# A change to a kernel

A Trainium2 kernel in Tile. Each change is traced through the code before it is run; then its result is given, and at the end why.

## The inputs

From the reference program:

~~~python
kernel_name = 'mk_gnn_resnorm_d1_gnn_r8_2c994b'
~~~

The reference program's inputs, by name, type and shape:

~~~text
x: float32 [6250, 64]
src: int32 [206250]
dst: int32 [206250]
edge_attr_64: float32 [206250, 64]
L0_gnn_u: float32 [1, 16]
L0_gnn_W1a: float32 [128, 128]
L0_gnn_b1a: float32 [128]
L0_gnn_W1b: float32 [64, 128]
L0_gnn_b1b: float32 [64]
L0_gnn_W2a: float32 [128, 128]
L0_gnn_b2a: float32 [128]
L0_gnn_W2b: float32 [64, 128]
L0_gnn_b2b: float32 [64]
L0_gnn_Wr: float32 [64, 128]
L0_gnn_br: float32 [64]
~~~

## The kernel

This version passes the check below. Parts that the changes do not touch are left out, as marked.

~~~python
import math
from contextlib import ExitStack
import concourse.bass as bass
import concourse.tile as tile
from concourse import mybir
from concourse._compat import with_exitstack
from concourse.masks import make_identity
F32 = mybir.dt.float32
F32R = mybir.dt.float32r
BF16 = mybir.dt.bfloat16
I32 = mybir.dt.int32
U16 = mybir.dt.uint16
# ... lines 13 to 15 left out
DRAM = bass.MemoryType.DRAM
P = 128
EPS = 1e-5
GRP = 52
SUB = 4
RUNS = 4
RED = 8
# ... lines 23 to 41 left out
):
    nc = tc.nc
    N, D = x.shape
    H = w1aT.shape[1]
    E = src.shape[0]
    NT = E // P
    NB = N // P + 1
    assert E % P == 0 and N % P != 0 and 2 * D == P and H == P
    NS = -(-(NT + NB) // (RUNS * RED)) * RUNS * RED
    RUN = NS // RUNS
    NPAD = NS - NT
    W = D + 2
    const = ctx.enter_context(tc.tile_pool(name="const", bufs=1))
    dram = ctx.enter_context(tc.tile_pool(name="dram", bufs=1, space=DRAM))
    rows = dram.tile([P * NS, W], F32, name="rows")
    sums = dram.tile([P * NS, D + 1], F32, name="sums")
# ... lines 58 to 71 left out
    before = const.tile([P, P], F32, name="before")
    nc.vector.tensor_scalar(before, diff_i, 0.0, None, op0=ALU.is_gt)
# ... lines 74 to 81 left out
    padrow = const.tile([P, W], F32, name="padrow")
    nc.vector.memset(padrow, 0.0)
    nc.vector.memset(padrow[:, D + 1 : D + 2], -1.0)
    eps = const.tile([P, 1], F32, name="eps")
    nc.vector.memset(eps, EPS)
    def load(ap, name):
        t = const.tile(list(ap.shape), F32, name=name)
        nc.scalar.dma_start(t, ap)
        return t
    def column(ap, name):
        t = const.tile([ap.shape[0], 1], F32, name=name)
        nc.scalar.dma_start(t, ap.rearrange("(p o) -> p o", o=1))
        return t
    def row(ap, name):
        t = const.tile([P, ap.shape[0]], F32, name=name)
        nc.scalar.dma_start(t, bass.AP(tensor=ap.tensor, offset=ap.offset, ap=[[0, P], [1, ap.shape[0]]]))
# ... lines 98 to 105 left out
    assert NT % GRP == 0 and GRP % SUB == 0
# ... lines 107 to 137 left out
    with tc.tile_pool(name="sort", bufs=1) as sp, tc.tile_pool(name="sort_ps", bufs=1, space=PSUM) as spp:
# ... lines 139 to 174 left out
        nc.vector.scalar_tensor_tensor(pads, tiles, float(P), total, op0=ALU.mult, op1=ALU.subtract)
# ... lines 176 to 190 left out
        for r in range(RUNS - 1):
            end = float((r + 1) * RUN - 1)
# ... lines 193 to 203 left out
    with (
        tc.tile_pool(name="slot", bufs=2) as slp,
        tc.tile_pool(name="slot1", bufs=1) as slp1,
        tc.tile_pool(name="orow", bufs=2) as op,
        tc.tile_pool(name="ew", bufs=3) as ew,
        tc.tile_pool(name="eps", bufs=2, space=PSUM) as eps_p,
    ):
# ... lines 211 to 213 left out
        def slots(c0, c1):
            n = c1 - c0
# ... lines 216 to 218 left out
            for b in range(NB):
                mask = slp.tile([P, n], U16, name="mask", padded_shape=[P, CH * GRP])
                nc.vector.tensor_scalar(mask, hi[:, c0:c1], float(b), None, op0=ALU.is_equal)
# ... lines 222 to 233 left out
            to_rows(rowidx[:, c0:c1], slot_i, n, slp1)
        def scatter(idx, data):
            s = nc.gpsimd.indirect_dma_start(
                out=rows,
# ... lines 238 to 243 left out
        def edges(g):
            msg = msgs.pop(g)
            orow = op.tile([P, GRP, W], F32, name="orow")
            nc.scalar.copy(orow[:, :, D:], aux[:, g * GRP : (g + 1) * GRP, :])
            for k0 in range(0, GRP, SUB):
# ... lines 249 to 260 left out
                nc.vector.tensor_add(
                    orow[:, k0 : k0 + SUB, :D], p2, b1b_t[:, None, :].to_broadcast([P, SUB, D])
# ... lines 263 to 280 left out
        for j in range(NPAD):
            scatter(padidx[:, j : j + 1], padrow)
# ... lines 283 to 285 left out
    np_ = ctx.enter_context(tc.tile_pool(name="node", bufs=1))
# ... lines 287 to 292 left out
    rows_v = rows.rearrange("(p r t) f -> p r t f", p=P, r=RUNS)
    sums_v = sums.rearrange("(p r t) f -> p r t f", p=P, r=RUNS)
    with (
        tc.tile_pool(name="rd", bufs=3) as rp,
        tc.tile_pool(name="rd_ps", bufs=6, space=PSUM) as rpp,
    ):
        was = None
        for t0 in range(0, RUN, RED):
            rt = rp.tile([P, RUNS, RED, W], F32, name="rt")
            nc.sync.dma_start(rt, rows_v[:, :, t0 : t0 + RED, :])
            oh = rp.tile([P, RUNS, RED, P], F32, name="oh")
            nc.vector.tensor_tensor(
                oh.rearrange("p r t n -> p (r t) n"),
                iota[:, None, :].to_broadcast([P, RUNS * RED, P]),
                rt.rearrange("p r t f -> p (r t) f")[:, :, D + 1 :].to_broadcast([P, RUNS * RED, P]),
# ... lines 308 to 310 left out
            for j in range(RED):
                ps = rpp.tile([P, RUNS, D + 1], F32, name="sum_ps")
                for r in range(RUNS):
                    nc.tensor.matmul(ps[:, r, :], oh[:, r, j, :], rt[:, r, j, : D + 1], start=True, stop=True)
                if was is None:
                    nc.vector.tensor_copy(acc[:, :, j, :], ps)
                else:
                    for r in range(RUNS):
                        t = r * RUN + t0 + j
# ... lines 320 to 326 left out
    with (
        tc.tile_pool(name="node1", bufs=1) as n1,
        tc.tile_pool(name="nw", bufs=3) as nw,
        tc.tile_pool(name="nw_ps", bufs=2, space=PSUM) as nps,
    ):
# ... lines 332 to 338 left out
        for r in range(RUNS - 1):
            part = n1.tile([P, NB, D + 1], F32, name="part")
            nc.vector.tensor_tensor(
                part,
                ends_at[:, r : r + 1, :].to_broadcast([P, NB, D + 1]),
                cross[:, r, :, None].to_broadcast([P, NB, D + 1]),
# ... lines 345 to 348 left out
        nc.vector.tensor_add(xb, zin[:, :, :D], br_t[:, None, :].to_broadcast([P, NB, D]))
# ... lines 350 to 352 left out
        for b0 in range(0, NB, SUB):
# ... lines 354 to 357 left out
            nc.vector.tensor_tensor(
                zin[:, bs, D:], agg[:, bs, :D], rc[:, bs, None].to_broadcast([P, n, D]), op=ALU.mult
# ... lines 360 to 379 left out
            st = nw.tile([P, SUB, 6], F32, name="st")
            for j in range(n):
                nc.vector.bn_stats(st[:, j, :], y[:, b0 + j, :])
                nc.vector.bn_aggr(mv[:, b0 + j, :], st[:, j, :])
# ... lines 384 to 386 left out
        for b in range(NB):
            nc.vector.tensor_scalar(
                y[:, b, :], y[:, b, :], mv[:, b, 0:1], rstd[:, b : b + 1], op0=ALU.subtract, op1=ALU.mult
            )
        nc.sync.dma_start(out[: NF * P].rearrange("(b p) f -> p b f", p=P), y[:, :NF, :])
        nc.sync.dma_start(out[NF * P :], y[:REM, NF, :])
NG = 13
WIN = 60
STEP = 43
EPOCHS = (114, 8, 2)
# ... lines 397 to 403 stand in the diff
SUMS, TILES = 3, 12
SEG = 9
PRE, AHEAD_FROM, EVERY = 9, 10, 2
RATES = {0: 55, 2: 18, 3: 10}
RING = 8
ROWS, EDGES, READS = 4, 4, 9
SPREAD = 4.8
EARLY = 30
# ... lines 412 to 420 stand in the diff
SORTED = 512
PACED = range(PRE, 123)
SIDES, ENATS, CHUNK = 2, 2, 2
ON_ACT = 1
NODES = 8
BANK = 512
def order_of(ngr):
    return [i * STEP % ngr for i in range(ngr)]
@with_exitstack
def fast_path(
# ... lines 431 to 453 left out
):
    nc = tc.nc
    D, N = xT.shape
    H = w1aT.shape[1]
    NT = srcT.shape[1]
    E = NT * P
    NB = N // P + 1
    NGR = NT // NG
    REM = N - (NB - 1) * P
    NE = len(EPOCHS)
    W = H + 2
    BLK = NG
    HALF = -(-NB // 2)
    COLS = BLK + 1
    T = COLS + 1
    FIXED = NB * SLOTS
    MAIN = WHOLE * SLOTS
    MID = FIXED - MAIN
    JT = JOINS * JOIN
    assert MAIN == RUN * (P - 2) and JOINS * MID == P - 2 and FIXED + SPARE <= SORTED and JOINS * SPARE == P
    WIDE = D + WIN
    order = order_of(NGR)
    assert NT % NG == 0 and NGR == sum(EPOCHS) and HEAD % BLK == 0 and sorted(order) == list(range(NGR))
    class Epoch:
        pass
    class Step:
        def __init__(self, epoch, at, lo, hi, last=False):
            self.epoch, self.at, self.lo, self.hi, self.last = epoch, at, lo, hi, last
    def joined(k):
        if not JOIN_FROM <= k < JOIN_TO:
            return 0
        return JOINS
# ... lines 486 to 491 left out
    def past_slots(nodes):
        mean = JOIN * P * nodes * (1 / N - 1 / E)
        at, first, second = math.exp(-mean), 0.0, 0.0
        for i in range(8 * SLOTS):
            more = max(0, i - SLOTS)
            first, second = first + more * at, second + more * more * at
            at *= mean / (i + 1)
        return first, second - first * first
    join_at = [sum(joined(j) for j in range(k)) for k in range(NGR + 1)]
    NJOIN = join_at[-1]
    def by_bin(of_bin, of_rest):
        return [of_bin] * (NB - 1) + [of_rest]
# ... lines 504 to 514 left out
    def own_of(b, nodes, k, lo, hi_):
        g = order[k]
        return max(
            0, min((g + hi_ / BLK) * N / NGR, b * P + nodes) - max((g + lo / BLK) * N / NGR, b * P)
        )
    epochs, at_blk = [], 0
    for e, n in enumerate(EPOCHS):
# ... lines 522 to 534 left out
        ep_.low = by_bin(low_of(0, n, ep_.first), low_of(NB - 1, n, ep_.first))
        ep_.steps, lo = [], by_bin(0, 0)
        for t in FULL[e]:
            at = next(k for k in range(n) if low_of(0, k, ep_.first) >= t)
            hi_ = by_bin(t, low_of(NB - 1, at, ep_.first))
            ep_.steps.append(Step(ep_, ep_.first + at, lo, hi_))
            lo = hi_
        assert all(a <= b for a, b in zip(lo, ep_.low))
        ep_.full = [*ep_.steps]
        if e == 0:
            mid = [(a + c) // 2 for a, c in zip(lo, ep_.cap)]
            ep_.steps.append(Step(ep_, ep_.end, lo, mid, True))
            lo = mid
        ep_.steps.append(Step(ep_, ep_.end, lo, ep_.cap, True))
        epochs.append(ep_)
    steps = [st for ep_ in epochs for st in ep_.steps]
# ... lines 551 to 562 stand in the diff
    const = ctx.enter_context(tc.tile_pool(name="fconst", bufs=1))
    dram = ctx.enter_context(tc.tile_pool(name="fdram", bufs=1, space=DRAM))
# ... lines 565 to 572 stand in the diff
    xrs = dram.tile([P, NB, D], F32, name="xrs")
    by_edge = ctx.enter_context(ExitStack())
    ep = by_edge.enter_context(tc.tile_pool(name="fedge", bufs=1))
    base_i = const.tile([1, NGR], I32, name="base_i")
    nc.sync.dma_start(base_i, first.rearrange("(o g) -> o g", o=1))
    rt_all = ep.tile([P, READS, RD * W], F32, name="rt")
    rts = [rt_all[:, i, :].rearrange("p (t f) -> p t f", f=W) for i in range(READS)]
    def lent(i, n):
        return rt_all.rearrange("p i f -> p (i f)")[:, i : i + n]
    src_i = lent(0, NT).bitcast(I32)
    nc.sync.dma_start(src_i[:, :HEAD], srcT[:, :HEAD])
    near_i = const.tile([P, NEAR], I32, name="near_i")
    nc.sync.dma_start(near_i[D:WIDE, :], first[:NEAR].rearrange("(o g) -> o g", o=1).to_broadcast([WIN, NEAR]))
    def load(ap, name):
        t = const.tile(list(ap.shape), F32, name=name)
        nc.sync.dma_start(t, ap)
        return t
    def column(ap, name):
        t = const.tile([ap.shape[0], 1], F32, name=name)
        nc.sync.dma_start(t, ap.rearrange("(p o) -> p o", o=1))
        return t
    w1x_t = const.tile([D + 1, H], F32, name="w1x_t")
# ... lines 595 to 597 left out
    mvs = const.tile([P, MV, W + 1], F32, name="mv")
    nc.vector.memset(mvs, 0.0)
    nc.scalar.dma_start(mvs[:D, :, :H], w1aT[D:, None, :].to_broadcast([D, MV, H]))
# ... lines 601 to 622 left out
    lo, hi = lohi[:, 0], lohi[:, 1]
    rowidx = ep.tile([P, RING * COLS], I32, name="rowidx")
    def bins(c0, c1):
        tmp_i = lent(NT, NT)[:, c0:c1].bitcast(I32)
        blks = slice(c0 // BLK, c1 // BLK)
        of = tmp_i.rearrange("p (k t) -> p k t", t=BLK)
        nc.vector.tensor_scalar(tmp_i, src_i[:, c0:c1], 7, None, op0=ALU.arith_shift_right)
        nc.vector.tensor_copy(hi[:, blks, :BLK], of)
        nc.vector.tensor_scalar(tmp_i, src_i[:, c0:c1], P - 1, None, op0=ALU.bitwise_and)
        nc.scalar.copy(lo[:, blks, :BLK], of)
    ident = const.tile([P, P], F32, name="ident")
    make_identity(nc, ident)
    nc.vector.tensor_copy(mvs[:, :, H:], ident[:, None, WIDE : WIDE + 3].to_broadcast([P, MV, 3]))
    nc.vector.tensor_tensor(mvs[:, :, W], mvs[:, :, W], mvs[:, :, H], op=ALU.add)
    padrow = const.tile([P, PADT * W], F32, name="padrow")
    nc.gpsimd.memset(padrow, 0.0)
    eps = const.tile([P, 1], F32, name="eps")
    nc.gpsimd.memset(eps, EPS)
    part = const.tile([P, NB, H + 1], F32, name="part")
    with (
        tc.tile_pool(name="orow", bufs=1) as op,
        tc.tile_pool(name="oh", bufs=3) as ohp,
        tc.tile_pool(name="slotp", bufs=1, space=PSUM) as slpp,
        tc.tile_pool(name="hps", bufs=1, space=PSUM) as hpp,
    ):
        class Places:
            def __init__(self, n):
                self.free = [hpp.tile([P, BANK], F32, name=f"h_ps{i}") for i in range(n)]
            def tile(self, shape, dtype, name, hold=False):
                place = self.free.pop(0)
                if not hold:
                    self.free.append(place)
                if len(shape) == 2:
                    return place[:, : shape[1]]
                return place[:, : shape[1] * shape[2]].rearrange("p (a b) -> p a b", b=shape[2])
            def kept(self, shape):
                return self.free[0], self.tile(shape, F32, "h_ps", hold=True)
        hp = Places(5)
        by_slot = ctx.enter_context(ExitStack())
        rp = by_slot.enter_context(tc.tile_pool(name="rhs", bufs=1))
        slp = by_slot.enter_context(tc.tile_pool(name="slot", bufs=2))
        slp1 = by_slot.enter_context(tc.tile_pool(name="slot1", bufs=1))
        slm = by_slot.enter_context(tc.tile_pool(name="joinp", bufs=4))
        orows = [op.tile([P, BLK, W], F32, name=f"orow{i}") for i in range(ROWS)]
        for r in orows:
            nc.gpsimd.memset(r[:, :, H], 1.0)
        sorts = [op.tile([P, JOINS * RUN + 1, W], F32, name=f"sorted{i}") for i in range(2)]
        overs = [op.tile([P, W + 1], F32, name=f"over{i}") for i in range(OVERS)]
# ... lines 671 to 673 left out
        class Top:
# ... lines 675 to 677 left out
            def tile(self, shape, dtype, name):
                return self.pool.tile(shape, dtype, name=name)
        def join_top():
# ... lines 681 to 685 left out
            t.rjs = [t.tile([P, JOINS * (FIXED + SPARE)], F32, f"rj{i}") for i in range(2)]
# ... lines 687 to 693 left out
        def last_top():
            top.held.close()
            t = Top("late")
            t.x = [t.tile([P, SUMS * P], F32, f"x_late{i}") for i in range(NODES)]
            t.xr = [t.tile([P, SUMS, D], F32, f"xr{i}") for i in range(NODES)]
# ... lines 699 to 714 left out
        def load_x(c):
            b0 = c * TILES
            n = min(TILES, NB - b0)
            have = min(N, (b0 + n) * P) - b0 * P
            x_of[c] = ohp.tile([P, TILES, P], F32, name="oh")
            x = x_of[c].rearrange("p b q -> p (b q)")
            if have < n * P:
                nc.vector.memset(x[:D, have : n * P], 0.0)
            nc.sync.dma_start(x_of[c][D : D + 1, :n, :], ones[:1, None, :].to_broadcast([1, n, P]))
            nc.sync.dma_start(x[:D, :have], xT[:, b0 * P : b0 * P + have])
        def load_nodes(i):
            if i < len(last_groups):
                b0, nb = bins_in(last_groups[i])
                nc.sync.dma_start(top.x[i % NODES][:, : nb * P], nqs[:, b0 * P : (b0 + nb) * P])
                nc.sync.dma_start(top.xr[i % NODES][:, :nb, :], xrs[:, b0 : b0 + nb, :])
        dst_j = lent(NT + HEAD, NGR * JT).bitcast(I32)
        base_j = lent(NT + HEAD + NGR * JT, NGR).bitcast(I32)
        assert HEAD + NGR * (JT + 1) <= NT
        def load_places():
            nc.sync.dma_start(dst_j, dstJ)
            nc.sync.dma_start(base_j, first.rearrange("(o g) -> o g", o=1).to_broadcast([P, NGR]))
        def joined_places():
            at_j = hp.tile([P, NGR], F32, name="h_ps")
            nc.vector.tensor_scalar(at_j, base_j, float(N - WIN), None, op0=ALU.min)
            nc.vector.tensor_tensor(
                rel_j, dst_j.rearrange("p (k t) -> p k t", t=JT), at_j[:, :, None].to_broadcast([P, NGR, JT]),
                op=ALU.subtract,
            )
# ... lines 743 to 750 left out
        def y_rows(c):
            b_hi = min(NB, (c + 1) * TILES)
            for b0 in range(c * TILES, b_hi, SUB):
                n = min(SUB, b_hi - b0)
                ps = hp.tile([P, SUB, H], F32, name="h_ps")
                for j in range(n):
                    b = b0 + j
                    nc.tensor.matmul(
                        ps[:, j, :], x_of[c][: D + 1, b - c * TILES, :], w1x_t, start=True, stop=True
                    )
                nc.scalar.copy(part[:, b0 : b0 + n, :H], ps[:, :n, :])
                if b0 + n == NB or (b0 + n) % (4 * SUB) == 0:
                    c0 = b0 // (4 * SUB) * (4 * SUB)
                    nc.scalar.dma_start(yv[:, c0 : b0 + n, :], part[:, c0 : b0 + n, :H])
        steady = slpp.tile([P, 512], F32, name="ramp")
        ramp = steady[:, : P // 2].bitcast(BF16)
# ... lines 767 to 796 left out
        state = {"rt": 0, "bad": 3}
# ... lines 798 to 802 left out
        assert RAMP + 2 + HALF * T + JT + NEAR + HALF <= BANK
        NQB = 2 * HALF
        assert NB == NQB - 1
# ... lines 806 to 813 left out
        NBAD = 15 + 5 * NE + 2 * sum(map(len, FULL))
        bad = const.tile([P, NBAD], F32, name="bad")
        nc.vector.memset(bad, 0.0)
        codes = [const.tile([P, SORTED], F32, name=f"codes{i}") for i in range(JOINS)]
        def join_consts():
            for i, c in enumerate(codes):
                mid, main, past_ = c[:, :MID], c[:, MID : FIXED], c[:, FIXED : FIXED + SPARE]
                if i > 0:
                    past_, main, mid = c[:, :SPARE], c[:, SPARE : SPARE + MAIN], c[:, SPARE + MAIN : FIXED + SPARE]
                nc.vector.memset(c[:, FIXED + SPARE :], -1.0)
                main = main.rearrange("p (r a b) -> p a r b", a=PARTS, r=RUN)
                mid = mid.rearrange("p (a b r) -> p a r b", a=PARTS, r=RUN)
                for a in range(PARTS):
                    for of, b0, n in ((main, 0, WHOLE), (mid, WHOLE, NB - WHOLE)):
                        for r in range(RUN):
                            nc.vector.tensor_scalar(
                                of[:, a, r], ramp[:, b0 : b0 + n], 64.0, BIG + a * RUN + r, op0=ALU.mult, op1=ALU.add
                            )
                nc.vector.tensor_scalar(past_, ramp[:, :SPARE], 2.0, 2 * BIG, op0=ALU.mult, op1=ALU.add)
        def wrong(tot, tiles, sign, pool):
            for b0, b1 in ((0, NB - 1), (NB - 1, NB)):
                assert len(set(tiles[b0:b1])) == 1
# ... lines 836 to 842 left out
        for ep_ in epochs:
            ep_.room = const.tile([P, NB], F32, name=f"room{ep_.name}{ep_.first}")
            runs = [b for b in range(NB) if b == 0 or ep_.cap[b] != ep_.cap[b - 1]]
            for b0, b1 in zip(runs, [*runs[1:], NB]):
# ... lines 847 to 854 left out
        def tiles_of(lo, hi_):
            t0 = lo
            while t0 < hi_:
                n = -(-(hi_ - t0) // -(-(hi_ - t0) // RD))
# ... lines 859 to 861 left out
        def bins_of(k):
            ep_ = epoch_of[k]
            j0, n = JOIN * joined(k), counted(k)
            oh = ohs.pop(k)
# ... lines 866 to 869 left out
            by_bin = oh.rearrange("p (b t) -> p b t", t=t)
            if j0:
                g = joined(k)
                joh = johs[k] = slp.tile([P, JOIN, g, NQB], BF16, name="joh", padded_shape=[P, JOIN, JOINS, NQB])
                nc.vector.tensor_tensor(
                    joh,
                    ramp[:, None, None, :NQB].to_broadcast([P, JOIN, g, NQB]),
                    hi[:, k, :j0].rearrange("p (j t) -> p t j", t=JOIN)[:, :, :, None].to_broadcast([P, JOIN, g, NQB]),
                    op=ALU.is_equal,
                )
            nc.vector.tensor_tensor(
                by_bin[:, :, 1:],
                bin_ramp[:, :, None].to_broadcast([P, 2 * HALF, n]),
                hi[:, k : k + 1, j0 : j0 + n].to_broadcast([P, 2 * HALF, n]),
                op=ALU.is_equal,
            )
            nc.vector.tensor_tensor_scan(had, on[:, : 2 * HALF * t], oh, 0.0, op0=ALU.mult, op1=ALU.add)
            oh, had = (v.rearrange("p (b t) -> p b t", t=t) for v in (oh, had))
            hads[k] = had
            return oh, had
        johs = {}
        ohs = {}
        def carried(k):
            t = counted(k) + 1
            oh = ohs[k] = slp.tile([P, 2 * HALF * t], BF16, name="bins", padded_shape=[P, 2 * HALF * T])
            by_bin = oh.rearrange("p (b t) -> p b t", t=t)
            if k == epoch_of[k].first:
                nc.vector.memset(by_bin[:, :, 0], 0.0)
            elif k < JOIN_FROM:
                nc.vector.tensor_tensor(
                    by_bin[:, :, 0], hads[k - 1][:, :, BLK], ramp[:, 1:2].to_broadcast([P, 2 * HALF]), op=ALU.mult
                )
            else:
                nc.scalar.copy(by_bin[:, :, 0], hads[k - 1][:, :, counted(k - 1)])
# ... lines 904 to 910 left out
        def counts_of(k, oh, had):
            for i, v in enumerate(places(k)):
                b = slice(i * v.shape[1], (i + 1) * v.shape[1])
                nc.tensor.matmul(v, less_ones, had[:, b, :], start=True, stop=False)
                nc.tensor.matmul(v[:, :, : counted(k)], less_before, oh[:, b, 1:], start=False, stop=True)
        def join_ranks(k):
            g = joined(k)
            v, oh = ranks(k), johs[k]
            nc.tensor.matmul(v, before_w, oh, start=True, stop=False)
            for t in range(1, JOIN):
                nc.tensor.matmul(v[:, t:], one_w, oh[:, : JOIN - t], start=False, stop=t == JOIN - 1)
# ... lines 922 to 924 left out
        def join_places(k):
# ... lines 926 to 928 left out
            at = slm.tile([P, JT], F32, name="z_at")[:, :n]
            nc.vector.tensor_reduce(at.rearrange("p (j t) -> p j t", t=JOIN), v, axis=mybir.AxisListType.X, op=ALU.max)
            more = slm.tile([P, JOIN, JOINS], BF16, name="z_more")
            nc.vector.tensor_scalar(
                more.rearrange("p t j -> p j t"), at.rearrange("p (j t) -> p j t", t=JOIN), BIG + SLOTS - 0.5, 2.0,
                op0=ALU.is_gt, op1=ALU.mult,
            )
            nc.vector.scalar_tensor_tensor(at, hi[:, k, :n], 64.0, at, op0=ALU.mult, op1=ALU.add)
            placed[k] = at, more
# ... lines 938 to 943 left out
        def join_at_slots(k):
            g = joined(k)
            n = JOIN * g
            at, _ = placed.pop(k)
            z = z_acts[k] = slm.tile([P, JT], F32, name="z_act")[:, :n]
            nc.vector.tensor_tensor(
                z.rearrange("p (j t) -> p j t", t=JOIN), past(k).rearrange("p t j -> p j t"),
                at.rearrange("p (j t) -> p j t", t=JOIN), op=ALU.max,
# ... lines 952 to 955 left out
        def slots(k):
            ep_ = epoch_of[k]
            at = (k - ep_.first) % SEG
            first_at = ep_.trash + ep_.stride - 1 - BIG
            if at == 0:
# ... lines 961 to 965 left out
            if over(k):
                nc.vector.tensor_scalar(
                    state["bin"][:, at, BLK:], hi[:, k, BLK:], float(ep_.stride), first_at, op0=ALU.mult, op1=ALU.add
# ... lines 969 to 983 left out
            nc.vector.scalar_tensor_tensor(
                rowidx[:, k % RING * COLS + j0 :][:, :n], row[:, 0], BIG - max(ep_.stride, ep_.trash) + 1,
                state["bin"][:, at, j0 : j0 + n], op0=ALU.max, op1=ALU.add,
            )
            if k + 1 == EARLY:
# ... lines 989 to 991 left out
            for st in ep_.full:
                if k + 1 == st.at:
                    full = slp1.tile([P, 2 * HALF], F32, name="full")
                    by_now(full)
                    wrong(full, st.hi, ALU.is_lt, slp)
# ... lines 997 to 1005 left out
        def marks(k, i):
            m = top.marks[(join_at[k] + i) % MARKS]
            z = z_ps[:, i * JOIN : (i + 1) * JOIN]
            n = JOIN - ON_ACT
            nc.vector.tensor_tensor(
                m[:, :n, :], codes[i][:, None, :].to_broadcast([P, n, SORTED]),
                z[:, :n, None].to_broadcast([P, n, SORTED]), op=ALU.is_equal,
# ... lines 1013 to 1016 left out
        def side(k, part_of):
# ... lines 1018 to 1022 left out
            elif part_of == 1:
                nc.vector.tensor_tensor(
                    s[:, :n, D:WIDE], ramp[:, None, :WIN].to_broadcast([P, n, WIN]),
                    rel_j[:, k, :n, None].to_broadcast([P, n, WIN]), op=ALU.is_equal,
# ... lines 1027 to 1029 left out
        def join(k, i):
            s, m = top.sides[k % SIDES], top.marks[(join_at[k] + i) % MARKS]
            ps = hp.tile([P, SORTED], F32, name="h_ps")
            for t in range(JOIN):
                at = i * JOIN + t
                of = (s[:, at, :], top.rests[k % SIDES][:, at, :])
                last = t == JOIN - 1
                for p, w in enumerate(of[::-1] if last else of):
                    done[k, f"turn{i}"] = nc.tensor.matmul(
                        ps[: w.shape[1], :], w, m[:, t, :], start=t + p == 0, stop=last and p == 1
                    ).ins.name
            rj = top.rjs[k % 2]
            if i == 0:
                nc.scalar.copy(rj[:, MID:][:, : FIXED + SPARE], ps[:, : FIXED + SPARE])
            else:
                nc.scalar.copy(rj[:, MID + FIXED + SPARE :], ps[:, : SPARE + MAIN])
                nc.scalar.copy(rj[:, :MID], ps[:, SPARE + MAIN : FIXED + SPARE])
        def join_rows(k):
            _, _, m = made[k]
            rj, rows, q = top.rjs[k % 2], sorts[k % 2], P - 2
            mains = (JOINS * MID, JOINS * MID + MAIN + JOINS * SPARE)
            for i, c0 in enumerate(mains):
                ps = hp.tile([P, BANK], F32, name="h_ps")
                for j in range(RUN):
                    done[k, "join"] = nc.tensor.matmul(
                        ps[:q, j * W : (j + 1) * W], rj[:, c0 + j * q : c0 + (j + 1) * q], m[:, :W], start=True, stop=True
                    ).ins.name
                nc.scalar.activation(
                    rows[:q, i * RUN : (i + 1) * RUN, :], ps[:q, : RUN * W].rearrange("p (j f) -> p j f", f=W), AF.Relu
                )
            ps = hp.tile([P, BANK], F32, name="h_ps")
            nc.tensor.matmul(ps[:q, :W], rj[:, :q], m[:, :W], start=True, stop=True)
            nc.tensor.matmul(ps[:, W : 2 * W + 1], rj[:, mains[0] + MAIN :][:, :P], m, start=True, stop=True)
            nc.scalar.activation(overs[k % OVERS], ps[:, W : 2 * W + 1], AF.Relu)
            nc.scalar.activation(rows[:q, JOINS * RUN, :], ps[:q, :W], AF.Relu)
        def join_store(k):
            q, j, rows = P - 2, join_at[k], sorts[k % 2]
            nc.sync.dma_start(
                fixed.rows[0][j * MAIN : (j + JOINS) * MAIN].rearrange("(i q r) f -> q i (r f)", q=q, r=RUN),
                rows[:q, : JOINS * RUN, :].rearrange("p (i r) f -> p i (r f)", r=RUN),
            )
            nc.sync.dma_start(fixed.rows[1][j * MID : (j + JOINS) * MID], rows[:q, JOINS * RUN, :])
            nc.vector.tensor_scalar(hi[:, k + OVER, BLK:], overs[k % OVERS][:, W:], -1.0, None, op0=ALU.add)
        def group(g):
            n = direct(g)
            rhs = rhss[g % EDGES][:, : n * P]
            if g < NEAR:
                all_of = dst[((g + 1) * NG - n) * P : (g + 1) * NG * P].rearrange("(o e) -> o e", o=1)
                s = nc.sync.dma_start(rhs[D:WIDE, :].bitcast(I32), all_of.to_broadcast([WIN, n * P]))
# ... lines 1079 to 1086 left out
            s = nc.sync.dma_start(
                rel,
                relt[g : g + 1, (NG - n) * P :].rearrange("o (h e) -> o h e", h=2).to_broadcast([WIN, 2, half]),
# ... lines 1090 to 1093 left out
            nc.sync.dma_start(m[D:WIDE, :H], ytab[bass.ds(w, WIN), :])
            return rhs, rel, m
        def columns(g, part_of=0):
# ... lines 1097 to 1106 left out
            if part_of == 0:
                nc.vector.tensor_tensor(
                    rhs[D:WIDE, :], rhs[D:WIDE, :].bitcast(I32),
                    near_f[D:WIDE, g : g + 1].to_broadcast([WIN, direct(g) * P]), op=ALU.is_equal,
                )
        def window(g):
            ps = hp.tile([P, H], F32, name="h_ps")
            nc.tensor.matmul(ps[D:WIDE, :], near[: D + 1, g, :], w1x_t, start=True, stop=True)
            nc.scalar.copy(mv[g % MV][D:WIDE, :H], ps[D:WIDE, :])
# ... lines 1116 to 1119 left out
        def reached(k, share):
            names = [name for at, name in phases[k] if at <= share * phases[k][-1][0]]
            return names[-1] if names else phases[k - 1][-1][1]
        def low_bits(k):
            j0 = JOIN * joined(k)
            nc.scalar.copy(orow_of(k, j0, BLK - j0)[:, :, H + 1], lo[:, k, j0:BLK])
        def hidden(k, parts):
            rhs, _, m = made[k]
            for k0, n in parts:
                ps = hp.tile([P, SUB, H], F32, name="h_ps")
                for j in range(n):
                    c = k0 + j
                    of = c - (BLK - direct(k))
                    done[k, c] = nc.tensor.matmul(
                        ps[:, j, :], rhs[:WIDE, of * P : (of + 1) * P], m[:WIDE, :H], start=True, stop=True
                    ).ins.name
                phase(k, 4 * H * n, done[k, c])
                nc.scalar.activation(orow_of(k, k0, n)[:, :, :H], ps[:, :n, :], AF.Relu)
        def scatter(k):
# ... lines 1139 to 1141 left out
            def behind_clears(s, is_first):
                if k == EARLY and is_first:
# ... lines 1144 to 1150 left out
            def ones_(j):
                t = k * COLS + j
                s = nc.gpsimd.indirect_dma_start(
                    out=ep_.rows,
# ... lines 1155 to 1157 left out
                    in_=overs[(k - OVER) % OVERS][:, :W] if j == BLK else orow_of(k, j)[:, 0, :],
# ... lines 1159 to 1170 left out
                if later:
                    tc.add_manual_dep(
                        s.ins, later,
                        mybir.DependencyInfo(mybir.DependencyClass.Sync, mybir.DependencyReason.DATA),
                        reason="first-layer rows are kept ahead of the scatters",
                    )
                for i, st in enumerate(ep_.full):
                    if st.at <= k:
                        tc.declare_no_dep(s.ins, group=f"reads{i}", reason="later edges have later slots")
                if k < EARLY:
                    tc.declare_no_dep(s.ins, group="cleared", reason="no edge has these slots yet")
                behind_clears(s, j == j0)
            for j in range(j0, j0 + counted(k)):
                ones_(j)
# ... lines 1185 to 1196 stand in the diff
            step = (NB - 1) // CLEAR
            parts = [(i * step, (i + 1) * step)] + [(NB - 1, NB)] * (i == CLEAR - 1)
            for b0, b1 in parts:
                lo, hi_ = ep_.low[b0], max(ep_.top[b0:b1])
                lo, hi_ = ep_.stride // P - hi_, ep_.stride // P - lo
                for l in range(lo, hi_, PADT):
                    c = min(l + PADT, hi_)
                    s = nc.scalar.dma_start(
                        v[b0:b1, l * P : c * P, :].rearrange("b (p r) f -> p b (r f)", p=P),
                        padrow[:, None, : (c - l) * W].to_broadcast([P, b1 - b0, (c - l) * W]),
                    )
                    if e == 0:
                        tc.declare_no_dep(s.ins, group="slots0", reason="no edge has these slots yet")
                        tc.add_to_no_dep_group("cleared", s.ins)
                        cleared.append(s.ins)
        def read(k, st, b0, nb, t0, n):
            rt = rts[state["rt"] % READS][:, : nb * n, :]
# ... lines 1214 to 1222 stand in the diff
                        p0 : p0 + P, (b0 - c0) * RUN * W : (b0 - c0 + nb) * RUN * W
                    ],
                )
                return rt
            v = rows_of(ep_)[b0 : b0 + nb, ep_.stride - (t0 + n) * P : ep_.stride - t0 * P, :]
            s = nc.sync.dma_start(
                rt.rearrange("p (b t) f -> p b (t f)", b=nb), v.rearrange("b (p t) f -> p b (t f)", p=P)
            )
            if not st.last:
                for j in range(st.at, k + 1):
                    tc.declare_no_dep(s.ins, group=f"{ep_.name}block{j}", reason="later edges have later slots")
                tc.add_to_no_dep_group(f"{ep_.name}reads{ep_.full.index(st)}", s.ins)
            of = range(max(st.at - 1 - LEAD, ep_.first) * COLS, st.at * COLS)
            for t in of:
                if t not in scattered:
                    continue
                tc.add_manual_dep(
                    s.ins, scattered[t],
                    mybir.DependencyInfo(mybir.DependencyClass.Sync, mybir.DependencyReason.DATA),
                    reason="edges that may have these slots",
                )
            return rt
# ... lines 1245 to 1255 stand in the diff
            return res
        def summed(reads, oh, of_bin, bins):
            tiles, at_tile = {b: [] for b in bins}, 0
            for st, b0, nb, t0, n, rt in reads:
                for j in range(nb):
                    if b0 + j in tiles:
                        tiles[b0 + j] += [(at_tile + t, rt[:, j * n + t, : H + 1]) for t in range(n)]
                    at_tile += n
            work = 0
# ... lines 1265 to 1271 stand in the diff
        def groups_of(stage):
            def size(b):
                return sum(st.hi[b] - st.lo[b] for st in stage)
            runs = []
            for b in range(NB):
                if size(b) == 0:
                    continue
                if not runs or len(runs[-1]) == SUMS or sum(map(size, runs[-1])) + size(b) > TILES:
                    runs.append([])
                runs[-1].append(b)
            res = []
            for run in runs:
                reads = []
                for st in stage:
                    i = 0
                    while i < len(run):
                        lo, hi_ = st.lo[run[i]], st.hi[run[i]]
                        nb, c = 1, hi_ - lo
                        while (
                            i + nb < len(run) and (st.lo[run[i + nb]], st.hi[run[i + nb]]) == (lo, hi_)
                            and (nb + 1) * c <= RD and not (st.epoch is fixed and run[i] + nb == WHOLE)
                        ):
                            nb += 1
                        reads += [(st, run[i], nb, t0, n) for t0, n in tiles_of(lo, hi_)]
                        i += nb
                res.append(reads)
            return res
# ... lines 1299 to 1301 left out
        last_groups = groups_of((steps[-1],))
# ... lines 1303 to 1307 left out
        def mark():
            if issued:
                g = issued.pop(0)
                g.oh = nodes_of(g.reads)
                marked.append(g)
        def collect(n):
            while len(totals) > n:
# ... lines 1315 to 1317 left out
                assert len({b in begun for b in bins_}) == 1
# ... lines 1319 to 1324 left out
        def sum_first(k):
# ... lines 1326 to 1329 left out
            g.place, g.ps = hp.kept([P, SUMS, H + 1])
            g.half = range(g.b0, g.b0 + -(-g.nb // 2))
            work, done[k, "first"] = summed(g.reads, g.oh, lambda b: g.ps[:, b - g.b0, :], g.half)
# ... lines 1333 to 1335 left out
        def sum_rest(k, g):
            if g.nb > len(g.half):
                work, done[k, "rest"] = summed(
                    g.reads, g.oh, lambda b: g.ps[:, b - g.b0, :], range(g.half.stop, g.b0 + g.nb)
# ... lines 1340 to 1344 left out
            mark()
            collect(1)
            return g
        def sum_next(k):
            return sum_rest(k, sum_first(k))
        epoch_of = [ep_ for ep_ in epochs for _ in range(ep_.end - ep_.first)]
        def tiles_in(groups):
            return sum(nb * n for g in groups for _, _, nb, _, n in g)
        groups_at, queue, credit = [[] for _ in range(NGR + 1)], [], 0
        early_on = epochs[0].full
# ... lines 1355 to 1361 stand in the diff
        for k in range(NGR + 1):
            for stage, at in zip(summing, open_at):
                if k == at:
                    queue += groups_of(stage)
            if k == NGR:
                groups_at[k] = queue
                break
            until = min(o for o in opens if o > k)
            credit += min(RATES[joined(k)], max(tiles_in(queue) - credit, 0) / (until - k))
            while queue and credit > 0:
# ... lines 1372 to 1379 left out
        for e in range(1, NE):
            clears.update({EARLY - 23 + 24 * e + 2 * i: (e, i) for i in range(CLEAR)})
        assert max(clears) < EPOCHS[0] and 5 + 2 * CLEAR <= EARLY
        def centred(w):
            n = w.shape[0]
# ... lines 1385 to 1415 left out
        assert JOIN_FROM - 3 < AHEAD_FROM - 1 and max(nodes_at) < JOIN_TO
# ... lines 1417 to 1426 left out
        assert NEXT % (SEG * BLK) == 0 and NEXT // BLK > max(bins_at) + 3
# ... lines 1428 to 1434 left out
        for k, ep_ in enumerate(epoch_of):
# ... lines 1436 to 1465 left out
            if k > 0 and joined(k - 1):
                join_rows(k - 1)
                made.pop(k - 1)
            if joined(k):
                g = sum_first(k) if due > 0 else None
            for i in range(1, joined(k)):
                marks(k, i)
            if after:
                side(k + 1, 0)
            if k + 2 < NEAR:
# ... lines 1476 to 1495 stand in the diff
            if k == NEAR - 5:
                nc.sync.dma_start(src_i[:, HEAD:], srcT[:, HEAD:])
            if k in bins_at:
                bins(*bins_at[k])
            if k in range_at:
                i, o = range_at[k]
                nc.vector.tensor_reduce(out_of[:NGR, i : i + 1], rel, axis=mybir.AxisListType.X, op=o)
            if k == 1:
                wn1b, wn2b = load(w1b, "wn1b"), load(w2b, "wn2b")
                b1b_c, b2b_c = column(b1b, "b1b_c"), column(b2b, "b2b_c")
                w2x_t = const.tile([D + 1, H], F32, name="w2x_t")
# ... lines 1507 to 1513 left out
            if k == 4:
# ... lines 1515 to 1523 left out
                wps = hp.tile([P, H + D], F32, name="h_ps")
                nc.tensor.matmul(wps[D : D + 1, :H], b1b_c, w2m_t, start=True, stop=True)
                nc.tensor.matmul(wps[D : D + 1, H:], b2b_c, wrz_t, start=True, stop=True)
                nc.vector.tensor_add(w2x_t[D:, :], w2x_t[D:, :], wps[D : D + 1, :H])
                nc.vector.tensor_add(wrx_t[D:, :], wrx_t[D:, :], wps[D : D + 1, H:])
# ... lines 1529 to 1531 left out
                wps = hp.tile([P, D + 1], F32, name="h_ps")
                nc.tensor.transpose(wps, w2x_t, ident[: D + 1, : D + 1])
                w2x_r = top.nx[:, : D + 1]
                nc.vector.tensor_copy(w2x_r, wps)
                wps = hp.tile([P, D], F32, name="h_ps")
                nc.tensor.matmul(wps[: D + 1, :], w2x_r, wzz_t, start=True, stop=True)
                nc.vector.tensor_add(wrx_t, wrx_t, wps[: D + 1, :])
                nc.vector.tensor_scalar(w2x_t, w2x_t, -1.0, None, op0=ALU.mult)
            if k in nodes_at:
                nodes_ahead(nodes_at[k])
            if k - 1 in nodes_at:
# ... lines 1543 to 1550 stand in the diff
            if not joined(k):
                g = sum_first(k) if due > 0 else None
            if k + 1 < NGR:
                slots(k + 1)
            if after:
                join_places(k + 1)
                side(k + 1, 2)
            if k > 0:
                hidden(k, (last_part,))
            for i in range(joined(k)):
                join(k, i)
# ... lines 1562 to 1577 left out
            if k > 0 and joined(k - 1):
                join_store(k - 1)
            if k >= LEAD:
                scatter(k - LEAD)
            for i in range(1, due):
                sum_next(k)
                issue(k)
            if due == 0:
                collect(0)
            if k == 1:
                y_rows(0)
# ... lines 1589 to 1595 stand in the diff
                places_in_windows()
        for k in range(NGR - LEAD, NGR):
            scatter(k)
        to_issue += groups_at[NGR]
        issue(NGR)
        while issued or marked:
            sum_next(NGR)
            issue(NGR)
        NF = N // P
        with tc.tile_pool(name="nw2", bufs=2) as nw2, tc.tile_pool(name="nw", bufs=3) as nw, tc.tile_pool(
            name="nw1", bufs=1
        ) as nw1, tc.tile_pool(name="nw5", bufs=5) as nw5:
            class Nodes:
                def __init__(self, g, i):
                    self.b0, self.nb = g.b0, g.nb
                    self.bins = slice(g.b0, g.b0 + g.nb)
                    self.nq, self.xr, self.i = top.x[i % NODES][:, : g.nb * P], top.xr[i % NODES], i
                def means(self):
                    rc = nw.tile([P, SUMS], F32, name="rc")[:, : self.nb]
                    nc.vector.tensor_scalar(rc, part[:, self.bins, H], 1.0, None, op0=ALU.max)
                    nc.vector.reciprocal(rc, rc)
                    self.rc = rc
                def scaled(self):
                    self.agg = nw2.tile([P, SUMS, H], F32, name="agg")
                    nc.gpsimd.tensor_tensor(
                        self.agg[:, : self.nb, :], part[:, self.bins, :H],
                        self.rc[:, :, None].to_broadcast([P, self.nb, H]), op=ALU.mult,
# ... lines 1623 to 1633 left out
                def residual(self):
# ... lines 1635 to 1639 left out
                    load_nodes(self.i + NODES)
# ... lines 1641 to 1653 left out
                def written(self):
# ... lines 1655 to 1660 left out
                    by.tensor_tensor(
                        y[:, :n, :], y[:, :n, :], rstd[:, :n, None].to_broadcast([P, n, D]), op=ALU.mult
# ... lines 1663 to 1698 left out
            nc.vector.tensor_scalar(
                cnt_all, part[:, :, H], 0.0, None, op0=ALU.add, op1=ALU.add, accum_out=sum_all
# ... lines 1701 to 1710 left out
            assert state["bad"] <= NBAD
# ... lines 1712 to 1720 left out
def kernel(**inputs):
# ... lines 1722 to 1725 left out
    n, e = x.shape[0], src.shape[0]
# ... lines 1727 to 1730 left out
    of = (np.asarray(order_of(src.size // (P * NG)))[:, None] * (P * NG) + np.arange(P * NG)).reshape(-1)
    src_o, dst_o, edge_o = src[of], dst[of], edge[of]
    firsts = [a.reshape((-1, NG, P) + a.shape[1:])[:, : JOINS * JOIN] for a in (edge_o, dst_o)]
    arrays = {
# ... lines 1735 to 1743 left out
        "edgeJ": firsts[0].transpose(0, 2, 1, 3).reshape(-1, P, JOINS * JOIN * edge.shape[1]),
# ... lines 1745 to 1752 left out
    ap = {
        k: nc.dram_tensor(k, a.shape, mybir.dt.from_np(a.dtype), kind="ExternalInput").ap()
# ... lines 1755 to 1757 left out
    out = nc.dram_tensor("out_dram", x.shape, F32, kind="ExternalOutput").ap()
    weights = [ap[k] for k in _WEIGHTS]
    with tile.TileContext(nc) as tc:
        with tc.tile_pool(name="flag", bufs=1) as fp:
# ... lines 1762 to 1769 left out
~~~

## The check

Each version is built for the chip and then run in the instruction-level simulator with its race detector on. The run must end, and the outputs must be finite and agree with the reference within bounds. A version can fail by a data race, a semaphore race, a deadlock, NaN or inf, wrong values, a read of memory that it has not written, or a refusal by the build. The simulator fills memory that was never written with NaN and refuses most reads of bytes that still belong to an earlier tile. Tile gives a tile its slot at its first write; tiles of one tag take their slots in the order in which the code first writes them, while other ready work may be reordered; a deadlock over slots is found when the kernel is built.

## Change 1, to the kernel above

~~~diff
--- before.py
+++ after.py
@@ -397,7 +397,7 @@
 NEAR = 8
 HEAD = 117
 NEXT = 468
-FULL = ((3, 6, 9, 12), (1,), ())
+FULL = ((3, 6, 9, 12, 15), (1,), ())
 BIG = 2.0**20
 LATE = 3
 RD = 6
@@ -412,9 +412,10 @@
 CLEAR = 12
 LEAD = 2
 JOIN, JOINS, MARKS = 3, 2, 3
-JOIN_FROM, JOIN_TO = 4, 110
+JOIN_FROM, JOIN_TO = 2, 115
 SLOTS, PARTS, WHOLE = 9, 3, 42
 RUN = SLOTS // PARTS
+GROUPS = 5
 SPARE = 64
 OVER = 4
 OVERS = 7
@@ -551,12 +552,15 @@
     fixed = Epoch()
     fixed.name, fixed.first, fixed.end = "fixed", JOIN_FROM, JOIN_TO
     fixed.steps, lo = [], by_bin(0, 0)
-    GROUPS = -(-NJOIN * PARTS // P)
     for i in range(GROUPS):
-        at = next(k for k in range(JOIN_TO + 1) if join_at[k] * PARTS >= min(P * (i + 1), NJOIN * PARTS))
+        at = next(k for k in range(JOIN_TO + 1) if join_at[k] * PARTS >= P * (i + 1))
         hi_ = by_bin((i + 1) * RUN, (i + 1) * RUN)
         fixed.steps.append(Step(fixed, at, lo, hi_))
         lo = hi_
+    FEW = NJOIN * PARTS - GROUPS * P
+    assert 0 < FEW * RUN <= P
+    hi_ = by_bin(GROUPS * RUN + 1, GROUPS * RUN + 1)
+    few = Step(fixed, JOIN_TO, lo, hi_)
     for ep_ in epochs:
         ep_.name, ep_.stride, ep_.top = "", max(ep_.cap) * P, ep_.cap
     PADT = 4
@@ -565,8 +569,7 @@
     for e, ep_ in enumerate(epochs):
         ep_.trash = P * sum(over(k) for k in range(ep_.first, ep_.end))
         ep_.rows = dram.tile([ep_.trash + NB * ep_.stride, W], F32, name=f"rows{e}")
-    ALL = -(-GROUPS * P // (PARTS * JOINS)) * JOINS
-    fixed.rows = [dram.tile([ALL * n, W], F32, name=f"fixed{n}") for n in (MAIN, MID)]
+    fixed.rows = [dram.tile([NJOIN * n, W], F32, name=f"fixed{n}") for n in (MAIN, MID)]
     relt = dram.tile([NGR, NG * P], BF16, name="relt")
     ytab = dram.tile([NB * P, H], F32, name="ytab")
     nqs = dram.tile([P, NB * P], F32, name="nqs")
@@ -1185,12 +1188,6 @@
         cleared, scattered = [], {}
         def rows_of(ep_):
             return ep_.rows[ep_.trash :].rearrange("(b s) f -> b s f", b=NB)
-        def clear_rest():
-            q = P - 2
-            for rows, n in zip(fixed.rows, (MAIN, MID)):
-                if ALL > NJOIN:
-                    v = rows[NJOIN * n :].rearrange("(q r) f -> q r f", q=q)
-                    nc.scalar.dma_start(v, padrow[:q, None, :W].to_broadcast([q, v.shape[1], W]))
         def clear(e, i):
             ep_ = epochs[e]
             v = rows_of(ep_)
@@ -1214,9 +1211,14 @@
             state["rt"] += 1
             ep_ = st.epoch
             if ep_ is fixed:
-                assert n == RUN
                 p0, i = t0 // RUN * P, int(b0 >= WHOLE)
                 c0, n_b = ((0, WHOLE), (WHOLE, NB - WHOLE))[i]
+                if n < RUN:
+                    q = FEW * RUN
+                    of = fixed.rows[i].rearrange("(p b r) f -> b p r f", b=n_b, r=RUN)
+                    for b in range(nb):
+                        nc.sync.dma_start(rt[:q, b, :], of[b0 - c0 + b, GROUPS * P :])
+                    return rt[:q]
                 nc.sync.dma_start(
                     rt.rearrange("p t f -> p (t f)"),
                     fixed.rows[i].rearrange("(p s) f -> p (s f)", s=n_b * RUN)[
@@ -1245,11 +1247,11 @@
         def nodes_of(reads):
             res, at_tile = ohp.tile([P, TILES, P], F32, name="oh"), 0
             for _, _, nb, _, n, rt in reads:
-                node = rt[:, :, H + 1]
+                node, q = rt[:, :, H + 1], rt.shape[0]
                 nc.vector.tensor_tensor(
-                    res[:, at_tile : at_tile + nb * n, :],
-                    ramp[:, None, :].to_broadcast([P, nb * n, P]),
-                    node[:, :, None].to_broadcast([P, nb * n, P]),
+                    res[:q, at_tile : at_tile + nb * n, :],
+                    ramp[:q, None, :].to_broadcast([q, nb * n, P]),
+                    node[:, :, None].to_broadcast([q, nb * n, P]),
                     op=ALU.is_equal,
                 )
                 at_tile += nb * n
@@ -1265,7 +1267,7 @@
             for b, of in tiles.items():
                 for i, (at, rows) in enumerate(of):
                     m = nc.tensor.matmul(
-                        of_bin(b), oh[:, at, :], rows, start=i == 0, stop=i == len(of) - 1
+                        of_bin(b), oh[: rows.shape[0], at, :], rows, start=i == 0, stop=i == len(of) - 1
                     )
                     work += 4 * (H + 1)
             return work, m.ins.name
@@ -1355,7 +1357,8 @@
         assert len(early_on) <= len(fixed.steps)
         summing = [
             *zip(early_on, fixed.steps),
-            *((st,) for st in (*fixed.steps[len(early_on) :], *steps[len(early_on) : -1])),
+            (steps[len(early_on)], few),
+            *((st,) for st in (*fixed.steps[len(early_on) :], *steps[len(early_on) + 1 : -1])),
         ]
         open_at = [min(max(st.at for st in stage) + LATE, NGR) for stage in summing]
         opens = sorted({*open_at, NGR})
@@ -1476,20 +1479,20 @@
                 window(k + 2)
             if k == JOIN_TO + 2:
                 top = last_top()
-            if 0 <= k - JOIN_TO - 3 < NODES:
-                load_nodes(k - JOIN_TO - 3)
+            if 0 <= k - JOIN_TO - 3 < NODES // 2:
+                load_nodes(2 * (k - JOIN_TO - 3))
+                load_nodes(2 * (k - JOIN_TO - 3) + 1)
             if k == 0:
+                load_places()
                 for c in range(3):
                     load_x(c)
             if k == 1:
-                load_places()
                 load_dst()
-            if k == 2:
-                for c in range(3, -(-NB // TILES)):
-                    load_x(c)
             if k + 2 < NGR:
                 columns(k + 2)
                 ahead = bins_of(k + 2)
+            if k == JOIN_FROM - 1:
+                joined_places()
             if after:
                 join_ranks(k + 1)
                 side(k + 1, 1)
@@ -1543,8 +1546,6 @@
                 nodes_store(nodes_at[k - 1])
             if k + 1 in nodes_at:
                 nodes_load(nodes_at[k + 1])
-            if k == EARLY:
-                clear_rest()
             if k in clears:
                 clear(*clears[k])
             issue(k)
@@ -1589,7 +1590,8 @@
             if k == 2:
                 y_rows(1)
                 y_rows(2)
-                joined_places()
+                for c in range(3, -(-NB // TILES)):
+                    load_x(c)
             if k == 3:
                 for c in range(3, -(-NB // TILES)):
                     y_rows(c)
~~~

### Trace

1. The hunks, in order.
 - `FULL[0]` gains 15: one more early step in epoch 0.
 - `JOIN_FROM, JOIN_TO` 4,110 → 2,115, and `GROUPS = 5`: moves `joined(k)`, `join_at`, `NJOIN`.
 - `fixed.steps`: five full groups. A remainder step `few` is added.
 - `fixed.rows` (DRAM) holds `NJOIN * n` rows, and `clear_rest` goes.
 - `read`: new branch for `n < RUN`, writing `rt[:q, b, :]` on the sync queue.
 - `nodes_of` and `summed`: partition count follows `rt` (tag "oh", matmul K).
 - `summing`: `few` rides with `steps[len(early_on)]`.
 - `load_nodes` in pairs; `load_places` at k=0; later `load_x` calls after `y_rows(2)`; `joined_places` at k=1.

2. Sizes. `MAIN == RUN * (P - 2)` gives 378 = 42·9, and `JOINS * MID == P - 2` gives MID = 63, so NB − 42 = 7 and NB = 49. NGR = 114+8+2 = 124. Joined k run 2..114, so NJOIN = 226 and NJOIN·PARTS = 678. FEW = 678 − 640 = 38 and FEW·RUN = 114, so `assert 0 < FEW * RUN <= P` holds. The loop's last trip needs join_at·3 ≥ 640, i.e. 214 joins, reached at k = 109, inside `range(JOIN_TO + 1)`.

3. Does every later read stay inside `fixed.rows`? The first has 226·378 rows; viewed with s = 126 it has 678 lines, and the fifth group takes 512..639. The second has 226·63 rows; s = 21 gives 678 again. The few read starts at `GROUPS * P` = 640 and takes 38. Everything is covered by `join_store`: j runs 0,2,..,224 and writes two blocks each time. No padding row remains to be read, so the loss of `clear_rest` leaves no unwritten bytes.

4. Does the view `"(p b r) f -> b p r f"` match the stored order? `join_consts` lays main out as `(r a b)`; `join_rows` puts (a b) on 126 partitions and r in the free axis; `join_store` writes `(i q r)`. A DRAM row is therefore i·378 + (a·42 + b)·3 + r, i.e. p = (i a), then b, then r. For mid, columns are `(a b r)` on 126 partitions, row = a·21 + b·3 + r. The view fits both. The two joins of one k are swapped in mid, but each row still holds its own bin, so the sum does not change.

5. The few DMA shapes. Destination `rt[:q, b, :]` is [114, W]; source `of[b, 640:]` is [38, 3, W]. Element counts agree, and order p, r maps to partition 3p + r. The partition axis is dim 0 on the SBUF side, so the warning about stepping partitions in later dims does not bite; only the DRAM side has three dims. Whether the builder wants equal ranks is not something the Trainium skill says. No printed line refuses it; this stays the weak spot.

6. Consumption. `tiles_of(15, 16)` gives t0 = 15, n = 1. `groups_of` limits nb to 6 and breaks at WHOLE, so one read never straddles the two tensors; `b0 - c0 + b` is in range (last: 48 − 42 = 6). `return rt[:q]` gives shape [114, nb, W]. `nodes_of` writes `res[:114, ...]`; `summed` reads `oh[: rows.shape[0], at, :]`, 114 rows against 114. Stale partitions 114..127 of `rt` and `oh` are never read. Both operands start at partition 0.

7. Is few read after its rows exist? Last `join_store(114)` is traced at k = 115; `few` has at = 115, opens at 118 through LATE. DRAM tiles are tracked by Tile, and this path declares no exemption, so the read waits.

8. Stage list. `early_on` has 5 entries, fixed.steps 5: the assert holds. `steps` begins with five full steps, then epoch 0's mid step, so `steps[5]` is that one (at 114), paired with few; the remainder runs from `steps[6]`. No step is dropped or doubled. Each group is bounded by TILES through `size(b)`, which counts few.

9. Can t = 15 be reached? Direct tiles in epoch 0: 2·13 + 112·7 = 810, about 16.6 tiles per bin, plus overflow rows, about one more tile. A spread of 4.8·√2200 ≈ 225 edges leaves about 15.8, above 15 near the end. `low_of` is left out, so this is an estimate; a failure would be a StopIteration at build. For `FULL[1]`, eight groups of about 34 edges, the first about 18, reach a low near 150 before the last, above 128.

10. Epoch 1 now receives overflow: k = 110..114 put codes in `hi[:, k + OVER]`, i.e. 114..118. `ep_.trash` becomes 5·128 = 640 there, by its own sum. `BIG - max(ep_.stride, ep_.trash) + 1` already served epoch 0, where trash exceeds stride, so the clamp stays non-negative for bin −1: lowest index 0. `overs` with seven slots: written at iteration k+1, scattered at k+6, rewritten at k+8. Safe.

11. Earlier start. `bins_of(2)` runs at k=0: `hi[:, 2, :6]` lies within HEAD = 117 columns, nine groups. `carried(2)` takes the else branch with `counted(1)`, thirteen if no overflow. `joined_places` at k=1 stands before `side(k + 1, 1)`, which reads `rel_j`. Its inputs come from `load_places` at k=0. `side(2, 0)` precedes it; its body is left out. Where `join_top` and `join_consts` are called is also left out; nothing printed shows them too late.

12. Does the moved load overwrite lent space? `dst_j` starts at NT + 117; `bins` over HEAD uses NT..NT+116. Later `bins` calls overlap it, but are traced after `joined_places`, and Tile orders the write behind that read.

13. `load_x(3)` and `(4)` take "oh" slots of chunks 0 and 1, whose readers `y_rows(0)`, `y_rows(1)` are traced earlier. `y_rows(3)` runs at k=3, after. `mark` tiles come only once stage one opens, k ≥ 24. No slot cycle.

14. `last_top` at k = 117; `rjs` and `made` of k = 114 are last used at 115. `load_nodes` indices 0..7 at k = 118..121, under 124, all eight buffers. Nodes stored before JOIN_TO by assert. Closed.

15. Weighing: no fault is found. The riskiest access is the 38×3 to 114-partition read; bounds close through `NJOIN * n` and values through `rows.shape[0]`. The build's view of that DMA and the left-out early joins remain open. The forecast is a pass.

Verdict before the run: it passes the check (chance of passing: 66 in 100).

### Result

The version passed the check. It also gave the right result on a Trainium2 chip.

## Why change 1 passed

A near version read memory that it had not written, or went out of bounds:

~~~text
RuntimeError: Attempt to read data for sbuf tensor x_late6_15984 (id: 1036) accessed memory that's potentially conflicting with
  - marks1_172 (line 682, id: 44)
~~~

From that version to this one:

~~~diff
--- before.py
+++ after.py
@@ -1480,6 +1480,7 @@
             if k == JOIN_TO + 2:
                 top = last_top()
-            if 0 <= k - JOIN_TO - 3 < NODES:
-                load_nodes(k - JOIN_TO - 3)
+            if 0 <= k - JOIN_TO - 3 < NODES // 2:
+                load_nodes(2 * (k - JOIN_TO - 3))
+                load_nodes(2 * (k - JOIN_TO - 3) + 1)
             if k == 0:
                 load_places()
~~~

The place where it could most easily have broken is the prefetch of the late node buffers. `last_top()` closes the earlier pool at `k == JOIN_TO + 2`, that is k = 117, and makes eight `x_late` and eight `xr` tiles. `Nodes` later reads `top.x[i % NODES]`.

The main loop has 114 + 8 + 2 = 124 trips, so k ends at 123. With `JOIN_TO` = 115 the prefetch starts at k = 118, which leaves six trips. The near version loads one index per trip: `0 <= k - JOIN_TO - 3 < NODES` would need k = 118 to 125, so only indices 0 to 5 are loaded. `load_nodes(self.i + NODES)` starts at 8, so nothing printed loads 6 or 7 first.

The message names exactly `x_late6` and the old owner `marks1`. That `marks1` is a tile of the closed pool is likely, since its creation is left out. The deciding rule comes from the check and the message: most reads of bytes that still belong to an earlier tile are refused, this one among them.

This version loads `2 * (k - JOIN_TO - 3)` and its successor at k = 118 to 121, so all eight are written before `Nodes`. In the passing kernel `JOIN_TO` = 110 gave k = 113 to 120, enough for one per trip.

The trace in hindsight. Step 14 decided it: it counted indices 0..7 at k = 118..121 against 124, though step 15 ranked the 38×3 read as riskier. One clause in step 14 is false: "Nodes stored before JOIN_TO by assert". The assert bounds `max(nodes_at)`, at most 114, while `nodes_store(nodes_at[k - 1])` runs one trip later, so at most k = 115, equal to `JOIN_TO` and still before 118. Step 6 gives 6 as the limit of nb, which is what `RD` alone allows; `SUMS` = 3 holds each run to three bins, so nb is at most 3, and the conclusion of the step stands. The result settles the builder's acceptance of the [38, 3, W] to [114, W] transfer in step 5 and the reachability of t = 15 in step 9. Step 9 rested on an estimate because `low_of` is left out; step 10 on the unseen `over` and caps; steps 11 and 12 on unseen callers and `bins_at`.

To carry over. When a change moves the start of a prefetch that issues a fixed number of loads per loop trip, count the trips left before the loop ends and check that every buffer index is loaded before its first reader.
